# A change to a kernel

A Trainium2 kernel in raw Bass. Each change is traced through the code before it is run; then its result is given, and at the end why.

## The inputs

The reference program's inputs, by name, type and shape:

~~~text
L0_attn_x: float32 [16, 256, 128]
L0_attn_W_in: float32 [384, 128]
L0_attn_W_out: float32 [128, 128]
L0_ffn_W1: float32 [8, 128, 512]
L0_ffn_b1: float32 [8, 512]
L0_ffn_W2: float32 [8, 512, 128]
L0_ffn_b2: float32 [8, 128]
L0_ffn_Wr: float32 [128, 8]
L0_ffn_br: float32 [8]
L1_attn_norm_w: float32 [128]
L1_attn_in_w: float32 [256, 128]
L1_attn_in_b: float32 [256]
L1_attn_gate_w: float32 [256, 128]
L1_attn_gate_b: float32 [256]
L1_attn_b_w: float32 [256, 256]
L1_attn_b_b: float32 [256]
L1_attn_c_w: float32 [256, 256]
L1_attn_c_b: float32 [256]
L1_attn_d_w: float32 [256, 256]
L1_attn_d_b: float32 [256]
L1_attn_out_w: float32 [128, 256]
L1_attn_out_b: float32 [128]
L1_attn_a_log: float32 [256]
L1_ffn_Wq: float32 [128, 2560]
L1_ffn_Wkv: float32 [128, 5120]
L1_ffn_Ws: float32 [128, 40]
L1_ffn_Wd: float32 [128, 40]
L1_ffn_Wo: float32 [64, 640]
L2_attn_wq: float32 [128, 64]
L2_attn_wk: float32 [128, 64]
L2_attn_wv: float32 [128, 64]
L2_attn_fcq_w: float32 [64, 1024]
L2_attn_fcq_b: float32 [1024]
L2_attn_fck_w: float32 [64, 1024]
L2_attn_fck_b: float32 [1024]
L2_attn_fcv_w: float32 [64, 1024]
L2_attn_fcv_b: float32 [1024]
L2_attn_fco_w: float32 [1024, 128]
L2_attn_fco_b: float32 [128]
L2_ffn_Wg: float32 [128, 8]
L2_ffn_W1: float32 [8, 128, 256]
L2_ffn_b1: float32 [8, 256]
L2_ffn_W2: float32 [8, 256, 128]
L2_ffn_b2: float32 [8, 128]
L3_attn_Wq: float32 [128, 128]
L3_attn_Wk: float32 [128, 128]
L3_attn_Wv: float32 [128, 128]
L3_attn_Wb: float32 [4, 128]
L3_attn_conv_q: float32 [128, 4]
L3_attn_conv_k: float32 [128, 4]
L3_attn_conv_v: float32 [128, 4]
L3_attn_fir_s: float32 [4, 32, 3]
L3_attn_fir_m: float32 [4, 32, 15]
L3_attn_fir_l: float32 [4, 32, 63]
L3_attn_gate_w: float32 [4, 5, 128]
L3_attn_gate_b: float32 [4, 5]
L3_attn_log_temp: float32 [4, 1]
L3_attn_eps_param: float32 [4, 1]
L3_attn_norm_w: float32 [32]
L3_attn_Wo: float32 [128, 128]
L3_ffn_Wg: float32 [128, 8]
L3_ffn_W_in: float32 [8, 128, 512]
L3_ffn_W_out: float32 [8, 256, 128]
~~~

## The kernel

This version passes the check below. Parts that the changes do not touch are left out, as marked.

~~~python
import numpy as np
import concourse.bass as bass
from concourse import mybir
from contextlib import ExitStack
from itertools import chain
F32, I32 = mybir.dt.float32, mybir.dt.int32
ALU = mybir.AluOpType
ACT = mybir.ActivationFunctionType
AX = mybir.AxisListType
LAYERS = [0, 1, 2, 3]
P = 128
BATCH, SEQ = 16, 256
TOKENS = BATCH * SEQ
# ... lines 14 to 47 left out
def event(slot, start, step, lag, count):
    n, rest = divmod(slot - start - lag, step)
    return n if rest == 0 and 0 <= n < count else None
# ... lines 51 to 131 left out
    def tensor(self, pe, on, beside=iter(()), logits=None):
# ... lines 133 to 150 left out
    def scalar(self, a, on, beside=iter(())):
# ... lines 152 to 168 left out
    def vector(self, v, on, beside=iter(())):
# ... lines 170 to 201 left out
    def vector_softmax(self, v, on, bias=None):
# ... lines 203 to 242 left out
    def vector_normalise(self, v, on, at, floor=None):
# ... lines 244 to 269 left out
class Places:
    def __init__(self, k, n, router, choices, nf, func, weights, banks, near, far, ring, stages_first, stage=None, block=None, compare=None):
# ... lines 272 to 293 left out
        self.slot = [far.take(TILES) for _ in range(choices)]
# ... lines 295 to 308 left out
        by_pair = tuple((what, s - lag) for s in m for what, lag in parts if 0 <= s - lag < self.pairs) + (("gates", 0),) * self.one
# ... lines 310 to 324 left out
    def wait(self, on, signal, table, what):
        if what in table:
            on.wait_ge(self.k.sem[signal], self.base[signal] + table.index(what) + 1)
    def mm_done(self, on, *what):
        self.wait(on, "moe_mm", self.MM, what)
    def act_done(self, on, *what):
        self.wait(on, "moe_act", self.ACT, what)
# ... lines 332 to 436 left out
    def scalar_stage(self, a, on, g, known=0):
# ... lines 438 to 594 left out
        before = len(range(i - 2, self.pairs, 3)) if i >= 2 else 0
# ... lines 596 to 624 left out
        signal, before = self.rows_signal(g)
# ... lines 626 to 650 left out
    def vector_residual(self, v, on, g, mixed):
# ... lines 652 to 655 left out
        self.wait(on, "moe_dve", self.MIXED, ("mixed", g))
# ... lines 657 to 678 left out
class Layer0:
# ... lines 680 to 889 left out
        yield from r.vector_softmax(v, on, bias=self.br)
# ... lines 891 to 898 left out
    STEPS = 9 * GROUPS + 4
    COUNT, NOTED, PAIRS, JOINS = 3, 4, 19, 66
    def join_due(self, step, lag):
        n = step - self.JOINS - lag
# ... lines 903 to 909 left out
    def tensor(self, pe, on):
        s, moe = self.k.sem, self.moe
        self.norm.tensor(pe, on, logits=self.tensor_logits)
        attention = self.tensor_attention(pe, on)
        for step in range(self.STEPS):
# ... lines 915 to 923 left out
    def scalar(self, a, on):
# ... lines 925 to 928 left out
        for step in range(self.STEPS):
# ... lines 930 to 938 left out
    def vector(self, v, on):
# ... lines 940 to 945 left out
        for step in range(self.STEPS):
# ... lines 947 to 977 left out
L1_UNITS = 2 * 3 * L1_E
# ... lines 979 to 982 left out
class Layer1:
# ... lines 984 to 1194 left out
    def unit(p):
        bt, u = divmod(p, L1_UNITS)
# ... lines 1197 to 1235 left out
    def turn_of(self, p):
        bt, i, kind, e = self.unit(p)
        return None if kind == 2 or e < L1_E - 1 else 4 * bt + 2 * i + kind
# ... lines 1239 to 1242 left out
    def tensor_turn(self, pe, on, p):
        s, n = self.k.sem, self.turn_of(p)
        if n is None:
            return
        on.wait_ge(s["l1_add"], 4 * (p // 5) + 4)
        self.wait_turn(on, s["l1_turned"], 2 * n + 2)
        for m in range(4):
            last = pe.transpose(self.b_turn[:, m * P:(m + 1) * P], self.sum_of(p)[:, m * P:(m + 1) * P], self.k.ident)
        last.then_inc(s["l1_turn_mm"], 1)
    def scalar_turn(self, a, on, p):
        s, n = self.k.sem, self.turn_of(p)
        if n is None:
            return
        bt, i, kind, e = self.unit(p)
        on.wait_ge(s["l1_turn_mm"], n + 1)
        on.wait_ge(s["l1_score_mm"], L1_H * (bt - 1))
        for half in range(2):
            dst = self.turned[bt % 2][kind][half].rearrange("p (m t) -> p m t", t=SEQ)[:, :, i * P:(i + 1) * P]
            src = self.b_turn[:, half * SEQ:(half + 1) * SEQ].rearrange("p (m t) -> p m t", t=P)
            a.activation(dst, src, ACT.Copy, scale=L1_DH ** -0.5 if kind == 0 else 1.0).then_inc(s["l1_turned"], 1)
# ... lines 1263 to 1305 left out
            on.wait_ge(s["l1_pt_mm"], n + 1)
            on.wait_ge(s["l1_pv"], n - 1)
            v.tensor_copy(self.pt[n % 2], self.b_turn[:, :]).then_inc(s["l1_pt"], 1)
    def scalar_turned_scores(self, a, on, n):
        if n % 4 != 0:
            s = self.k.sem
            on.wait_ge(s["l1_pt_mm"], n + 1)
            on.wait_ge(s["l1_pv"], n - 1)
            a.activation(self.pt[n % 2], self.b_turn[:, :], ACT.Copy).then_inc(s["l1_pt_act"], 1)
    def tensor_times_v(self, pe, on, n):
        s, bt, h = self.k.sem, n // L1_H, n % L1_H
        on.wait_ge(*self.turned_scores(n))
        on.wait_ge(s["l1_add"], 4 * (6 * bt + 5) + 4)
        if h == 0:
            on.wait_ge(s["l1_o"], 2 * bt)
        c = slice(h * L1_DH, (h + 1) * L1_DH)
        for i in range(2):
            for jc in range(2):
                last = mm(pe, self.b_o[i][:, c], self.pt[n % 2][:, jc * SEQ + i * P:jc * SEQ + (i + 1) * P],
                          self.acc_v[(2 * bt + jc) % 4][:, c], first=jc == 0, last=jc == 1)
        last.then_inc(s["l1_pv"], 1)
    def vector_outputs(self, v, on, bt):
        s = self.k.sem
        on.wait_ge(s["l1_exp"], 2 * L1_H * (bt + 1))
        v.reciprocal(self.rs[bt % 2], self.rs[bt % 2]).then_inc(s["l1_inverse"], 1)
        on.wait_ge(s["l1_inverse"], bt + 1)
        on.wait_ge(s["l1_pv"], L1_H * (bt + 1))
        on.wait_ge(s["l1_kept"], 10 * bt)
        for i in range(2):
            v.tensor_tensor(heads(self.o[i]), heads(self.b_o[i][:, :]),
                            self.sums(bt)[:, :, i].unsqueeze(2).to_broadcast([P, L1_H, L1_DH]), ALU.mult).then_inc(s["l1_o"], 1)
    def gpsimd_kept(self, gp, on, n):
        s, bt, i, e = self.k.sem, n // 10, n // 5 % 2, n % 5
        g, tile = bt // BPG, TPG // BPG * (bt % BPG) + i
        on.wait_ge(s["l1_o"], 2 * bt + 2)
        on.wait_ge(s["l1_over"], n - 1)
        gp.tensor_tensor(self.kept[n % 2].rearrange("p (d h) -> p h d", h=L1_H), heads(self.o[i]), self.per_head(self.mask[g % 3], tile, 1, e),
                         ALU.mult).then_inc(s["l1_kept"], 1)
    def vector_over_heads(self, v, on, n):
        s, m, e = self.k.sem, n // 5, n % 5
        on.wait_ge(s["l1_kept"], n + 1)
        on.wait_ge(s["l1_comb_turn"], m - 1)
        v.tensor_reduce(self.heads_mixed[m % 2][:, e * L1_DH:(e + 1) * L1_DH],
                        self.kept[n % 2].rearrange("p (d h) -> p d h", h=L1_H), AX.X, ALU.add).then_inc(s["l1_over"], 1)
    def tensor_turn_mixed(self, pe, on, m):
        s = self.k.sem
        on.wait_ge(s["l1_over"], 5 * (m + 1))
        self.wait_misc(on, s["l1_at"], 2 * m + 2)
        for c, w in L1_PIECES:
            last = pe.transpose(self.b_misc[0:w, c * P:(c + 1) * P], self.heads_mixed[m % 2][:, c * P:c * P + w], self.k.ident)
        last.then_inc(s["l1_comb_turn"], 1)
    def scalar_turned_mixed(self, a, on, m):
        s = self.k.sem
        on.wait_ge(s["l1_comb_turn"], m + 1)
        on.wait_ge(s["l1_comb_out"], m - 1)
        a.activation(self.at[m % 2][:, 0:2 * P], self.b_misc[:, 0:2 * P], ACT.Copy).then_inc(s["l1_at"], 1)
        a.activation(self.at[m % 2][0:64, 2 * P:3 * P], self.b_misc[0:64, 2 * P:3 * P], ACT.Copy).then_inc(s["l1_at"], 1)
    def tensor_project_out(self, pe, on, m):
        s = self.k.sem
        on.wait_ge(s["l1_at"], 2 * m + 2)
        self.wait_misc(on, s["l1_fo"], m + 1)
        for c, w in L1_PIECES:
            last = mm(pe, self.b_misc[:, 0:P], self.Wo[0:w, c, :], self.at[m % 2][0:w, c * P:(c + 1) * P], first=c == 0, last=c == 2)
        last.then_inc(s["l1_comb_out"], 1)
    def scalar_projected(self, a, on, m):
        s, t = self.k.sem, m % TPG
        on.wait_ge(s["l1_comb_out"], m + 1)
        on.wait_ge(s["l1_gated"], m // TPG)
        if t == 0:
            on.wait_ge(s["residual"], GROUPS * self.n + m // TPG)
        a.activation(self.fo[:, t * P:(t + 1) * P], self.b_misc[:, 0:P], ACT.Copy).then_inc(s["l1_fo"], 1)
    def scalar_silu(self, a, on, g):
        s = self.k.sem
        on.wait_ge(s["l1_fo"], TPG * (g + 1))
        a.activation(self.fo, self.fo, ACT.Silu).then_inc(s["l1_silu"], 1)
    def vector_residual(self, v, on, g):
        k, s = self.k, self.k.sem
        on.wait_ge(s["l1_silu"], g + 1)
        on.wait_ge(s["l1_mixed"], g + 1)
        v.tensor_tensor(self.fo, self.fo, self.mixed[g % 2], ALU.mult).then_inc(s["l1_gated"], 1)
# ... lines 1386 to 1391 stand in the diff
                h = event(slot, L1_UNITS * (bt + 1) + 4, 3, lag, L1_H)
                if h is not None:
                    return L1_H * bt + h
        return None
    def combined(self, slot, lag):
        for bt in range(max(0, slot // L1_UNITS - 4), min(BATCH, slot // L1_UNITS)):
            j = event(slot, L1_UNITS * (bt + 2) + 8, 2, lag, 10)
            if j is not None:
                return 10 * bt + j
        return None
    def tensor_ahead(self, pe, on):
        self.tensor_merge(pe, on)
        for _ in range(3):
            yield
        self.tensor_route(pe, on, 0)
    def scalar_ahead(self, a, on):
        for _ in range(4):
            yield
        on.wait_ge(self.k.sem["l1_small"], self.SMALL)
        a.activation(self.a_log, self.a_log, ACT.Sigmoid, scale=-1.0).then_inc(self.k.sem["l1_decay"], 1)
        self.scalar_route(a, on, 0)
    def vector_ahead(self, v, on):
        s = self.k.sem
        self.vector_merge(v, on)
        for _ in range(5):
            yield
        on.wait_ge(s["l1_decay"], 3)
        for c in range(2):
            v.tensor_scalar(self.decay[:, c, :], self.one, self.a_log[:, c:c + 1], None, ALU.mult).then_inc(s["l1_decay"], 1)
        on.wait_ge(s["l1_decay"], 5)
        for n, _ in enumerate(self.vector_route(v, on, 0)):
            if n % 4 == 3:
                yield
    def tensor(self, pe, on):
        self.norm.tensor(pe, on, self.tensor_ahead(pe, on))
        beside = None
        for slot in range(self.SLOTS):
            g, rest = divmod(slot, 2 * L1_UNITS)
            if rest == 0 and g < GROUPS:
# ... lines 1431 to 1438 stand in the diff
                self.tensor_turn_scores(pe, on, n)
            if (n := self.attended(slot, 8)) is not None:
                self.tensor_times_v(pe, on, n)
            if (n := self.combined(slot, 3)) is not None and n % 5 == 4:
# ... lines 1443 to 1450 stand in the diff
        s = self.k.sem
        self.norm.scalar(a, on, self.scalar_ahead(a, on))
        beside = None
        for slot in range(self.SLOTS):
# ... lines 1455 to 1462 stand in the diff
                self.scalar_turned_scores(a, on, n)
            if (n := self.combined(slot, 3)) is not None and n % 5 == 4:
                self.scalar_turned_mixed(a, on, n // 5)
            if (n := self.combined(slot, 5)) is not None and n % 5 == 4:
# ... lines 1467 to 1473 stand in the diff
    def vector(self, v, on):
        s = self.k.sem
        self.norm.vector(v, on, self.vector_ahead(v, on))
        beside, route = None, iter(())
        for slot in range(self.SLOTS):
            g, rest = divmod(slot, 2 * L1_UNITS)
            if rest == 0 and g < GROUPS:
                beside = self.vector_recurrence(v, on, g)
            if rest == L1_UNITS and g + 1 < GROUPS:
                route = self.vector_route(v, on, g + 1)
            if slot < L1_UNITS * BATCH:
                self.vector_product(v, on, slot)
            if (n := self.attended(slot, 0)) is not None:
                self.vector_max(v, on, n)
            if (n := self.attended(slot, 4)) is not None:
                self.vector_turned_scores(v, on, n)
            if (n := self.attended(slot, 9)) is not None and n % L1_H == L1_H - 1:
                self.vector_outputs(v, on, n // L1_H)
            if (n := self.combined(slot, 1)) is not None:
# ... lines 1493 to 1499 stand in the diff
        s = self.k.sem
        on.wait_ge(s["residual"], GROUPS * self.n)
        gp.memset(self.one, 1.0).then_inc(s["l1_decay"], 1)
        gp.memset(self.h[0], 0.0).then_inc(s["l1_decay"], 1)
        for slot in range(self.SLOTS):
            if 0 <= slot - 2 < L1_UNITS * BATCH:
                self.gpsimd_add(gp, on, slot - 2)
            if (n := self.combined(slot, 0)) is not None:
                self.gpsimd_kept(gp, on, n)
    def sync(self, sp, on):
        pass
def layouts1(a):
    T = lambda n: a[n].T
    cols16 = np.concatenate([columns(a["L1_attn_" + n]) for n in
                             ("in_b", "gate_b", "b_b", "c_b", "d_b", "a_log", "out_b", "norm_w")] +
                            [np.zeros((P, 2), np.float32)], axis=1)
    H, E, DH = L1_H, L1_E, L1_DH
    by_one = lambda w: w.reshape(P, H, E, DH).transpose(0, 2, 1, 3).reshape(P, E * H * DH)
    kv = a["L1_ffn_Wkv"].reshape(P, 2, H * E * DH)
    return {"L1_Iw": T("L1_attn_in_w"), "L1_Gw": T("L1_attn_gate_w"), "L1_Bw": T("L1_attn_b_w"),
            "L1_Cw": T("L1_attn_c_w"), "L1_Dw": a["L1_attn_d_w"], "L1_Ow": T("L1_attn_out_w"), "L1_cols": cols16,
            "L1_Wsd": np.concatenate([a["L1_ffn_Ws"], a["L1_ffn_Wd"]], axis=1),
            "L1_Wq": by_one(a["L1_ffn_Wq"]), "L1_Wk": by_one(kv[:, 0]), "L1_Wv": by_one(kv[:, 1]),
            "L1_Wo": a["L1_ffn_Wo"].reshape(DH, E, P).transpose(1, 0, 2).reshape(E * DH, P)}
L2_HEADS, L2_DH, L2_FF = 16, 64, 2
L2_PAIRS = L2_HEADS // 2
L2_UNITS = BPG * L2_PAIRS
class Layer2:
    def __init__(self, k, n, nth):
        self.k, self.n = k, n
        region, work = k.arena(0), k.arena("work")
        take = region.take
        self.Wqk, self.Wv = take(P), take(P)
        self.Fqk, self.Fv, self.Fv_b = take(2 * GW), take(2 * GW), take(2 * GW)
        self.Fo = take(L2_PAIRS * P).rearrange("p (c n) -> p c n", c=L2_PAIRS)
        c = take(2 * L2_PAIRS + 1)
        self.cols, self.q_b, self.k_b, self.o_b = c, c[:, 0:8], c[:, 8:16], c[:, 16:17]
        self.Wg = take(EXPERTS)
        self.Fk = work.take(2 * GW)
        self.v = [work.ring(2) for _ in range(TPG)]
        self.q, self.kk = work.ring(2), work.ring(2)
        self.p, self.pt, self.o, self.mixed = work.ring(6), work.ring(4), region.ring(2), work.ring(GROUPS)
        self.mx, self.rs = work.ring(8, 8), work.ring(4, 8)
        self.norm = Norm(k, n, self.p[0:3], k.bank[0:4])
        b = k.bank
        self.b_score, self.b_moe, self.b_turn, self.b_o, self.b_misc, self.b_fo = b[0:3], b[3], b[4], b[5], b[6], b[7]
        self.router = Router(k, n, nth, self.Wg, self.b_misc, work, k.route_steps)
        block = work.take(4 * TPG * ROW)
        self.moe = Places(k, n, self.router, 2, L2_FF, ACT.Relu, k.ins["L2_Wx"], self.b_moe, region, work, 2, 0, block=block, compare=block)
        self.moe.biased_by(take(TPG * P), work.take(2 * P))
        k.signals("l2_small", "l2_big", "l2_misc", "l2_joint", "l2_v", "l2_qk", "l2_score", "l2_max", "l2_exp",
                  "l2_sum", "l2_p", "l2_pt_mm", "l2_pt", "l2_pt_act", "l2_pv", "l2_o", "l2_fold", "l2_mixed")
    SMALL = 16 * 9
    def load(self, sp, on):
        s, ins = self.k.sem, self.k.ins
        for dst, src in ((self.Wg, ins["L2_Wg"][:, :]), (self.Wqk, ins["L2_Wqk"][:, :]), (self.Wv[0:L2_DH, :], ins["L2_Wv"][:, :]),
                         (self.cols, ins["L2_cols"][:, :]), (self.moe.b_out, ins["L2_b_out"][:, :]), (self.Fqk, ins["L2_Fqk"][:, :]),
                         (self.Fv[0:L2_DH, :], ins["L2_Fv"][:, :]),
                         (self.Fv_b, ins["L2_Fv_b"][:, :].broadcast_to([P, L2_HEADS * L2_DH])),
                         (self.Fo, ins["L2_Fo"][:, :].rearrange("(c p) n -> p c n", p=P))):
            sp.dma_start(dst, src).then_inc(s["l2_small"], 16)
        self.k.sync_empty(sp, self.moe.x_rows, self.moe.tiles * P, "l2_big")
    JOINT = 6
    def tensor_joint(self, pe, on):
        s, b = self.k.sem, self.k.bank[4:8]
        on.wait_ge(s["l2_small"], self.SMALL)
        for c in range(2):
            for half in range(2):
                r = slice(half * L2_DH, (half + 1) * L2_DH)
                mm(pe, b[2 * c + half][:, :], self.Wqk[r, :], cols(self.Fqk, c)[r, :]).then_inc(s["l2_misc"], 1)
        yield
        for c in range(2):
            on.wait_ge(s["l2_joint"], c + 1)
            mm(pe, b[c][:, :], self.Wv[0:L2_DH, :], cols(self.Fv, c)[0:L2_DH, :]).then_inc(s["l2_misc"], 1)
        yield
    def tensor_logits(self, pe, on, g):
        on.wait_ge(self.k.sem["l2_joint"], 3)
        self.router.tensor_logits(pe, on, g)
    def vector_joint(self, v, on):
        s, b = self.k.sem, self.k.bank[4:8]
# ... lines 1580 to 1587 left out
    def shared(self, slot):
        g, rest = divmod(slot, L2_UNITS)
        if 4 <= rest < 8 and 0 <= g < GROUPS:
            yield "v", g, rest
        if 12 <= rest and g + 1 < GROUPS:
            yield "v", g + 1, rest - 12
# ... lines 1594 to 1686 left out
    def tensor_turn(self, pe, on, n, half):
        s, h = self.k.sem, 2 * n + half
        on.wait_ge(s["l2_p"], 2 * h + 2)
        self.wait_turned_scores(on, h - 1)
        for jc in range(2):
            for i in range(2):
                last = pe.transpose(self.b_turn[:, jc * SEQ + i * P:jc * SEQ + (i + 1) * P],
                                    self.p[h % 6][:, i * SEQ + jc * P:i * SEQ + (jc + 1) * P], self.k.ident)
        last.then_inc(s["l2_pt_mm"], 1)
# ... lines 1696 to 1809 left out
    def due(self, slot, lag):
        return slot - lag if 0 <= slot - lag < self.ALL else None
    def pair_end(self, slot, lag):
        n = slot - lag
# ... lines 1814 to 1820 left out
        for slot in range(self.FIRST, self.LAST):
# ... lines 1822 to 1844 left out
        for slot in range(self.FIRST, self.LAST):
# ... lines 1846 to 1864 left out
        for slot in range(self.FIRST, self.LAST):
# ... lines 1866 to 1970 left out
def unit_due(q, slot, lag):
    n = event(slot, L3_UNIT_SLOT, L3_UNIT_STEP, lag, L3_UNITS_OF[q])
# ... lines 1973 to 1978 left out
def events(parts):
    return tuple((what, unit_due(q, slot, lag)) for q in range(QUARTERS) for slot in range(L3_BEGIN, L3_PERIODS[q]) for what, lag in parts
                 if unit_due(q, slot, lag) is not None)
def join_due(slot, lag):
    return L3_JOINS.index(slot - lag) if slot - lag in L3_JOINS else None
def joins(parts):
    return tuple((what, join_due(slot, lag)) for slot in range(L3_BEGIN, L3_PERIODS[-1]) for what, lag in parts
                 if join_due(slot, lag) is not None)
# ... lines 1987 to 1994 left out
class Layer3:
# ... lines 1996 to 2021 left out
        self.slot, self.kept, self.gate = [[take(TILES) for _ in range(2)] for _ in range(3)]
# ... lines 2023 to 2277 left out
        slot, kept, weight = self.slot[which], self.kept[which], r.weight()
# ... lines 2279 to 2940 left out
    def filter_slot(self, slot):
# ... lines 2942 to 2944 left out
        half, rest = divmod(n, L3_STRIPS // 2 + GROUPS)
        return (half * (L3_STRIPS // 2) + rest, None) if rest < L3_STRIPS // 2 else (None, (half, rest - L3_STRIPS // 2))
# ... lines 2947 to 2959 left out
        self.norm.tensor(pe, on, logits=self.tensor_logits)
        on.wait_ge(s["ln_done"], GROUPS * (self.n + 1))
        self.tensor_paths(pe, on, 0)
        for slot in range(self.FIRST):
# ... lines 2964 to 3017 left out
        for slot in range(self.FIRST):
# ... lines 3019 to 3065 left out
        for slot in range(self.FIRST):
# ... lines 3067 to 3233 left out
def kernel(**inputs):
# ... lines 3235 to 3243 left out
    return np.ascontiguousarray(r.results[0]["out_x"].T).reshape(BATCH, SEQ, P)
~~~

## The check

Each version is built for the chip and then run in the instruction-level simulator with its race detector on. The run must end, and the outputs must be finite and agree with the reference within bounds. A version can fail by a data race, a semaphore race, a deadlock, NaN or inf, wrong values, a read of memory that it has not written, or a refusal by the build. The simulator fills memory that was never written with NaN and refuses most reads of bytes that still belong to an earlier tile.

## Change 1, to the kernel above

~~~diff
--- before.py
+++ after.py
@@ -1386,6 +1386,13 @@
         on.wait_ge(s["l1_gated"], g + 1)
         v.tensor_tensor(cols(k.xT, g), cols(k.xT, g), self.fo, ALU.add).then_inc(s["residual"], 1)
     SLOTS = L1_UNITS * (BATCH + 2) + 40
+    def turn_due(self, slot, lag):
+        for wait in (8, 9):
+            p = slot - lag - wait
+            if 0 <= p < L1_UNITS * BATCH and wait == 8 + (p % L1_UNITS == 9):
+                return p
+        return None
+    STEPS = (4, 8, 12, 16, 24, 34, 38, 42, 46, 54)
     def attended(self, slot, lag):
         for bt in ((slot - lag - 34) // L1_UNITS - 1, (slot - lag - 34) // L1_UNITS):
             if 0 <= bt < BATCH:
@@ -1431,8 +1438,6 @@
                 beside = self.tensor_recurrence(pe, on, g)
             if slot < L1_UNITS * BATCH:
                 self.tensor_product(pe, on, slot)
-            if 0 <= slot - 8 < L1_UNITS * BATCH:
-                self.tensor_turn(pe, on, slot - 8)
             if (n := self.attended(slot, 0)) is not None and n % 2 == 0:
                 self.tensor_score(pe, on, n)
             if (n := self.attended(slot, 4)) is not None:
@@ -1443,8 +1448,10 @@
                 self.tensor_turn_mixed(pe, on, n // 5)
             if (n := self.combined(slot, 5)) is not None and n % 5 == 4:
                 self.tensor_project_out(pe, on, n // 5)
-            if slot % 4 == 2:
+            if rest in self.STEPS:
                 next(beside, None)
+            if (p := self.turn_due(slot, 0)) is not None:
+                self.tensor_turn(pe, on, p)
             if rest == L1_UNITS and 0 < g + 1 < GROUPS:
                 self.tensor_route(pe, on, g + 1)
     def scalar(self, a, on):
@@ -1455,8 +1462,8 @@
             g, rest = divmod(slot, 2 * L1_UNITS)
             if rest == 0 and g < GROUPS:
                 beside = self.scalar_recurrence(a, on, g)
-            if 0 <= slot - 8 < L1_UNITS * BATCH:
-                self.scalar_turn(a, on, slot - 8)
+            if (p := self.turn_due(slot, 1)) is not None:
+                self.scalar_turn(a, on, p)
             if (n := self.attended(slot, 1)) is not None:
                 self.scalar_exp(a, on, n)
             if (n := self.attended(slot, 4)) is not None:
@@ -1467,7 +1474,7 @@
                 self.scalar_projected(a, on, n // 5)
                 if n // 5 % TPG == TPG - 1:
                     self.scalar_silu(a, on, n // 5 // TPG)
-            if slot % 4 == 2:
+            if rest in self.STEPS:
                 next(beside, None)
             if rest == L1_UNITS and 0 < g + 1 < GROUPS:
                 self.scalar_route(a, on, g + 1)
@@ -1493,7 +1500,7 @@
                 self.vector_over_heads(v, on, n)
             if (n := self.combined(slot, 6)) is not None and n % 20 == 19:
                 self.vector_residual(v, on, n // 20)
-            if slot % 4 == 2:
+            if rest in self.STEPS:
                 next(beside, None)
             next(route, None)
     def gpsimd(self, gp, on):
~~~

### Trace

1. The diff, hunk by hunk.
 - New `turn_due(slot, lag)` maps a slot to a product index p, with a delay of 8, or 9 when `p % L1_UNITS == 9`. New `STEPS` is a tuple of ten values of `rest`.
 - Tensor: the call `tensor_turn(pe, on, slot - 8)` is removed from its place before the scores.
 - Tensor: the recurrence steps at `rest in self.STEPS`, and the turn is issued after it, with p from `turn_due(slot, 0)`. It touches bank `b_turn` and semaphore `l1_turn_mm`.
 - Scalar: `scalar_turn` takes p from `turn_due(slot, 1)`, so it runs one slot later. It touches `turned`, `l1_turn_mm` and `l1_turned`.
 - Scalar and vector: the recurrence steps at `STEPS` in place of `slot % 4 == 2`.

2. The constants come first. `L1_UNITS = 2 * 3 * L1_E`. `gpsimd_kept` splits n with `n // 5 % 2` and `n % 5` into i and e, and `vector_over_heads` takes e as `n % 5`, so L1_E is 5 and L1_UNITS is 30. The largest entry of `STEPS`, 54, lies inside the period `2 * L1_UNITS` = 60.

3. Which p carry a real turn? `turn_of` gives None if `kind == 2 or e < L1_E - 1`, else `4 * bt + 2 * i + kind`. The body of `unit` is partly left out, but the wait `4 * (p // 5) + 4` in `tensor_turn` makes five consecutive p one sum, so e is 4 at u = 4, 9, 14, 19, 24, 29. The wait `n + 1` on `l1_turn_mm` needs n to rise with p. That makes i the outer and kind the inner index: u = 4, 9, 19, 24 give n = 4bt + 0, 1, 2, 3, and u = 14 and 29 are kind 2. This agrees with `tensor_times_v`, which waits for sum `6 * bt + 5` as the last of the values. In particular p = 9 is turn n = 1, and the special case in `turn_due` is aimed at it.

4. `turn_due` by hand, lag 0.
 - Slot 12: wait 8 gives p = 4, and 8 == 8 + 0 holds. It returns 4, turn n = 0.
 - Slot 17: wait 8 gives p = 9, and 8 == 8 + 1 is false. Wait 9 gives p = 8, and 9 == 8 + 0 is false. It returns None.
 - Slot 18: wait 8 gives p = 10, and 10 % 30 is not 9, so 8 == 8 + 0 holds and it returns 10 at once. The pass with wait 9, which would give p = 9, is never reached.
 - Slot 19 returns 11.
 - Slot 27 returns 19, n = 2. Slot 32 returns 24, n = 3.

 Is p = 9 returned at any other slot? Only slots 17 and 18 can produce it, by delays of 8 and 9. Slot 17 rejects it and slot 18 returns 10 before looking.

5. Does the end of the range help? For bt = 15, p = 459 is looked at in slots 467 and 468. Slot 468 with wait 8 gives p = 460, which is below 480 and returned first. So the loss occurs in every one of the 16 batches. `turn_due(slot, 1)` shifts both delays by one and drops the same p for the scalar engine: slot 19 returns 10.

6. What counts arrive? `last.then_inc(s["l1_turn_mm"], 1)` runs once per turn issued. Issued turns per batch are u = 4, 19, 24, that is three, so 48 in all. `scalar_turn` waits `on.wait_ge(s["l1_turn_mm"], n + 1)` with n still from `turn_of`, which counts four per batch. For n = 0 it needs 1 and has 1. For p = 19, n = 2, it needs 3, while tensor has then issued n = 0 and n = 2, which is 2.

7. Can a later turn release it? The lines of `wait_turn` are left out, so whether n = 3 on the tensor side passes without the missing evacuation is not decided here. Grant that it does: the count reaches 3 at slot 32 and scalar n = 2 goes on, but n = 3 then needs 4, which comes only from the next batch. The deficit is one per batch. For bt = 15 the last turn, n = 63, needs 64, and only 48 can ever be posted. No printed line elsewhere increments `l1_turn_mm`; an extra source is not in view. The scalar queue therefore stops however lenient the hidden waits are.

8. Does stopping the scalar queue stop the rest? It issues `scalar_turned_scores`, whose `l1_pt_act` belongs to the handover to `tensor_times_v`, and `l1_fo`, on which its own Silu and then `vector_residual` depend. With those absent the vector's `residual` increments for this layer stop, so the kernel cannot end. The engines meet only through semaphores, as the Trainium skill's architecture page states, so nothing times the wait out.

9. Could another failure come first? The absent n = 1 leaves the kind 1 half of `turned` for i = 0 unwritten. A reader of it follows scores whose waits lie in left-out lines. If those waits count `l1_turned`, that count is short too: scalar n = 0 posts 2 and then halts at n = 2. The reader would then wait and not read unwritten bytes.

10. The recurrence steps. The old gate gave 15 calls per period (rest 2, 6, ..., 58) and the new one gives 10. The number of yields in the three recurrence generators is left out, so whether 10 drain them stays open. `rest` is defined in all three loops by the `divmod` lines, and `beside` is set at slot 0, before the first step at rest 4, so no `next(None)` occurs.

11. Moving the tensor turn behind the scores and `tensor_times_v` could change who last holds `b_turn`. `wait_turn` governs that and is not printed. The question is overtaken by the missing turn.

12. Weighing. The certain fault is the lost p with `p % 30 == 9`: 48 increments against a wait for 64, with the first shortfall at n = 2 of the first batch. It holds on every schedule. The reduced step count is only possible trouble. The forecast is a hang, with the scalar engine waiting on `l1_turn_mm`.

Verdict before the run: it deadlocks (chance of passing: 4 in 100).

### Result

The version deadlocked.

~~~text
DeadlockException: Deadlock detected!
simulate(): machine quiescent with 53 timeline(s) still parked — deadlock:
  core 0 I-14267: parked on SemWait { wait: SyncWait { sync_type: semaphore, id: 179, ant_name: Some("l1_prod"), wait_mode: sem_ge_imm, wait_value: Some(32), wait_reg: None }, receive_overhead_ns: 8 }
  core 0 I-175: parked on SemWait { wait: SyncWait { sync_type: semaphore, id: 101, ant_name: Some("residual"), wait_mode: sem_ge_imm, wait_value: Some(16), wait_reg: None }, receive_overhead_ns: 0 }
  core 0 I-1807: parked on SemWait { wait: SyncWait { sync_type: semaphore, id: 176, ant_name: Some("l1_scored"), wait_mode: sem_ge_imm, wait_value: Some(2), wait_reg: None }, receive_overhead_ns: 7 }
  core 0 I-18122: parked on SemWait { wait: SyncWait { sync_type: semaphore, id: 182, ant_name: Some("l1_turned"), wait_mode: sem_ge_imm, wait_value: Some(6), wait_reg: None }, receive_overhead_ns: 29 }
[cut]
~~~

## Trying a fix

Steps 4 to 7 found it: `turn_due` drops p = 9. The cut message's `l1_turned` wait for 6 is `2 * n + 2` at n = 2, likely set through `wait_turn`. Testing wait 9 first supplies the turn; the displaced p = 10 has no turn.

~~~diff
--- before.py
+++ after.py
@@ -1388,5 +1388,5 @@
     SLOTS = L1_UNITS * (BATCH + 2) + 40
     def turn_due(self, slot, lag):
-        for wait in (8, 9):
+        for wait in (9, 8):
             p = slot - lag - wait
             if 0 <= p < L1_UNITS * BATCH and wait == 8 + (p % L1_UNITS == 9):
~~~

Slot 18 now returns 9, slot 17 still returns None and slot 19 returns 11. All four turns of a batch reach tensor and scalar, one slot apart, so `l1_turn_mm` can reach 64. The delay of 9 stays. The remaining risk is the ten entries of `STEPS`: a recurrence generator that needs more calls would be cut short, and its yields are left out. Bank handovers in `wait_turn` are also hidden. A pass is the likelier outcome. Chance of passing: 80 in 100.

The patched version passed the check.

The run confirms that the four turns of a batch are enough to end the deadlock, and that the ten entries of `STEPS` suffice in the simulator; the patched version was not run on a chip. The patch cures the fault and gives up no part of the change: the delay of 9 stays, and only p = 10, which has no turn, is passed over. The link from the wait for 6 to `wait_turn` was a guess at left-out lines.

## Why change 1 failed

The deciding rule is that, where each increment adds 1, a wait for at least a count needs that many increments; it comes from the code, where the waits stay numbered by `turn_of` for every turn while the lookup issues fewer. The earlier kernel tried every p through `slot - 8`, which could skip none.

A chip would hang too (not run): the Trainium skill's page on debugging hangs lists unsatisfiable semaphore waits as a cause.

The trace in hindsight. The forecast was right, by the real cause. Steps 4 and 6 decided it, and both hold.

Step 7 granted that a later turn might pass `wait_turn`; the parked `l1_turned` wait makes it likely that the tensor queue stops as well, in the first batch. That grant, the index order in step 3 and the reader in step 9 rested on left-out lines.

The patched version keeps the ten-entry `STEPS` and the later place of the tensor turn, so the doubts in steps 10 and 11 cause no failure in the simulator.

To carry over. When a per-slot call becomes a lookup that returns one index at the first match, run it at the slots where a delayed index meets an undelayed one, and count the increments against waits still numbered for every index.
